# A change to a kernel

A Trainium2 kernel in raw Bass. Each change is traced through the code before it is run; then its result is given, and at the end why.

## The inputs

The reference program's inputs, by name, type and shape:

~~~text
L0_attn_x: float32 [2, 1024, 128]
L0_attn_Wq: float32 [128, 128]
L0_attn_Wk: float32 [128, 128]
L0_attn_Wv: float32 [128, 128]
L0_attn_Wo: float32 [128, 128]
L0_attn_lq1: float32 [4]
L0_attn_lk1: float32 [4]
L0_attn_lq2: float32 [4]
L0_attn_lk2: float32 [4]
L0_attn_rms_w: float32 [8]
L0_ffn_W_r: float32 [128, 128]
L0_ffn_W_k: float32 [128, 128]
L0_ffn_W_v: float32 [128, 128]
L0_ffn_mu_r: float32 [128]
L0_ffn_mu_k: float32 [128]
~~~

## The kernel

This version passes the check below. Parts that the changes do not touch are left out, as marked.

~~~python
import math
from contextlib import ExitStack
import concourse.bass as bass
from concourse import mybir
F32 = mybir.dt.float32
BF16 = mybir.dt.bfloat16
ALU = mybir.AluOpType
ACT = mybir.ActivationFunctionType
AX = mybir.AxisListType
P = 128
BANK = 512
HEADS = 16
D = P // HEADS // 2
VW = 2 * D
SUBS = 4
PAIR = 2
# ... lines 17 to 27 left out
MAX_UNITS = [
# ... lines 29 to 38 left out
NU = len(MAX_UNITS)
MSLOTS = 4
# ... lines 41 to 54 left out
NSEL = sum(map(len, DIAG))
SEL_BY = [sum(map(len, DIAG[: k + 1])) for k in range(NQ)]
BLOCKS_OF = [(0, 3), (1, 2)]
def sum_pieces(k):
    pieces = []
    for c, kb, col, w in QUADS[k]:
        first = 4 - w // P
        for ab, own in enumerate(BLOCKS_OF):
            blocks = [q for q in own if q >= first]
            if blocks:
# ... lines 65 to 76 stand in the diff
SUMS_SLOT = ex_slot(TURN_AT, 1) + 1
MAXIMA_SLOT = ex_slot(MAXIMA_AT, 1) + 1
RING = ex_slot(NQ - 1, 1) + 1
assert RING % EX_BANKS == 0
TILE_AT = {ex_slot(b, i): 2 * b + i for b in range(NQ) for i in range(2)}
def wait(eng, sem, value):
    if isinstance(value, int) and value <= 0:
        return
    eng.wait_ge(sem, value)
def build(nc, x, Wq, Wk, Wv, Wo, lq1, lk1, lq2, lk2, rms_w, W_r, W_k, W_v, mu_r, mu_k, out):
    B, S, _ = x.shape
    NB = S // P
    NT = B * NB
    NCH = NT * P // BANK
    GPB = 2 * HEADS // SUBS
    NG = B * GPB
    NSUB = NG * SUBS
    NPAIR = NSUB // PAIR
# ... lines 95 to 97 left out
    w_bounce = nc.dram_tensor("w_bounce", (HEADS, VW), F32, kind="Internal").ap()
# ... lines 99 to 104 left out
    HEAD = 2 * SUBS * D
# ... lines 106 to 108 left out
    with ExitStack() as ctx:
        def sb(name, shape, dt=F32):
            return ctx.enter_context(nc.sbuf_tensor(name, shape, dt))
# ... lines 112 to 135 left out
        q_chunks = sb("q_chunks", [STRIP - FILL, SUBS], BF16)
        k_chunks = sb("k_chunks", [STRIP - FILL, SUBS], BF16)
        q_fills = sb("q_fills", [STRIP - FILL, NB, SUBS, STRIP], BF16)
        k_fills = sb("k_fills", [STRIP - FILL, NB, SUBS, STRIP], BF16)
        mask_zero = sb("mask_zero", [P, SUBS, P], BF16)
        mask = sb("mask", [P, SUBS, P], BF16)
        pick = sb("pick", [P, SUBS, P], BF16)
        parts = [[sb(f"part_{w}{a}", [P, B, S], BF16) for a in range(3)] for w in "qk"]
        rest = sb("rest", [P, 4, BANK])
        v_all = sb("v_all", [P, NG * NB * 2 * VW])
        v_grp = [sb(f"v_grp{i}", [P, NB, 2, STRIP + VPAD]) for i in range(2)]
        qm = [sb(f"qm{i}", [P, S], BF16) for i in range(2)]
        km = [sb(f"km{i}", [P, S], BF16) for i in range(2)]
        qe = [sb(f"qe{i}", [P, S], BF16) for i in range(2)]
        ke = [sb(f"ke{i}", [P, S], BF16) for i in range(2)]
        max_strips, exp_strips = slice(PAIR * STRIP, P), slice(0, PAIR * STRIP)
        part_max = [sb(f"part_max{i}", [P, PAIR, NB * MSLOTS]) for i in range(2)]
        row_max = sb("row_max", [P, PAIR * NB])
        turn_max = sb("turn_max", [P, P // (PAIR * NB), PAIR * NB], BF16)
        max_rows = sb("max_rows", [2 * PAIR * NB, P], BF16)
# ... lines 156 to 164 stand in the diff
        sq4 = sb("sq4", [P, NB * 2, 4])
        sq2 = sb("sq2", [P, NB * 2, 2])
        sq1 = sb("sq1", [P, NB * 2])
        sq_eps = sb("sq_eps", [P, NB * 2])
        r_rms = sb("r_rms", [P, NB * 2])
        eps_tile = sb("eps_tile", [P, NB * 2])
        attn_n = sb("attn_n", [P, NB * NG * 2 * VW])
        ex = ctx.enter_context(nc.psum_tensor("ex", [P, EX_BANKS, BANK], F32))
        acc = ctx.enter_context(nc.psum_tensor("acc", [P, BANK], F32))
        mx = [ctx.enter_context(nc.psum_tensor(f"mx{i}", [P, 2, BANK], F32)) for i in range(2)]
# ... lines 175 to 179 left out
        pairs = o_scaled[:].rearrange("p (a s x) w -> p a s (x w)", s=2, x=4)
        attn_chunks = attn[:].rearrange("p (h i b c) w -> p c b h i w", h=2, i=2, b=2)
        r_rms_chunks = r_rms[:].rearrange("p (h i b c) -> p c b h i", h=2, i=2, b=2).unsqueeze(5)\
            .broadcast_to([P, 2, 2, 2, 2, VW])
        attn_blocks = attn_n[:].rearrange("p (c q n h w) -> p n c h q w", c=2, q=NB // 2, n=NG, h=2)
        half_pairs = o_scaled[:].rearrange("p (a s b c) w -> p c a s b w", s=2, b=2, c=2)
        attn_halves = attn[:].rearrange("p (a b c) w -> p c a b w", b=2, c=2)
        def attn_out(n, c, ab):
            first, last = BLOCKS_OF[ab]
            return attn_blocks[:, n, c, :, first:last + 1:last - first, :]
        def mx_of(n, pr, m):
            return mx[(m + pr) % 2]
        names = """x_in0 x_in1 wqk_in wv_in w_in small_in bounce_in rms_in
                   ident fills_set fills_in mask_set vpad_set xcol_set
                   xt_done xt_copied_a xt_copied_d proj_done hi_done rest_done mid_done lo_done
                   v_done v_copied_a v_copied_d wt_done mu_ready wt_scaled lam_dots lam_exped lam_done rms_done
                   rows_head rows_b0 rows_b1 qkm_in0 qkm_in1 qke_in0 qke_in1 max_rows_in v_grp_set parts_set
                   max_scored maxed combined max_split max_turned max_copied
                   scored exped masked summed acc_copied acc_turned o_stored
# ... lines 199 to 205 stand in the diff
        s_qke = [s["qke_in0"], s["qke_in1"]]
        def pair_of_chunks(t):
            return t[:].rearrange("p b t -> p (b t)").bitcast(F32).rearrange("p (c t) -> p c t", c=2)
        attnT, k_relu, k_act = map(pair_of_chunks, parts[0])
        r_tanh, z0 = map(pair_of_chunks, parts[1][0:2])
        y = xT[:].rearrange("p (t c) -> p t c", t=NT)
        z = y
        res = v_all[:].rearrange("p (t c) -> p t c", t=NT)
        st1 = sb("st1", [P, NT, 6])
        mv1 = sb("mv1", [P, NT, 2])
# ... lines 216 to 219 left out
        st2 = sb("st2", [P, NT, 6])
        mv2 = sb("mv2", [P, NT, 2])
        ve2 = sb("ve2", [P, NT])
        rs2 = sb("rs2", [P, NT])
        nm2 = sb("nm2", [P, NT])
        shift2 = sb("shift2", [P, NT])
        minus_half = sb("minus_half", [P, NB * 2])
        block = ctx.enter_context(nc.Block())
        def load_max_rows(sp, n, pr):
            wait(sp, s["max_scored"], NU * (n - 1))
            sp.dma_start(qm[pr][max_strips, :], q_pair[n]).then_inc(s_qkm[pr], 16)
            sp.dma_start(km[pr][max_strips, :], k_pair[n]).then_inc(s_qkm[pr], 16)
        def load_exp_rows(sp, n, pr):
            wait(sp, s["scored"], 2 * NQ * (n - 1))
            sp.dma_start(qe[pr][exp_strips, :], q_pair[n]).then_inc(s_qke[pr], 16)
            sp.dma_start(ke[pr][exp_strips, :], k_pair[n]).then_inc(s_qke[pr], 16)
        def place_maxima(sp, n, pr, visit):
            wait(sp, s_qke[pr], ROW_LOADS * (visit + 1))
            wait(sp, s["max_copied"], n + 1)
            for e in range(2):
                sp.dma_start(qe[pr][FILL + e:PAIR * STRIP:STRIP, :].rearrange("j (q t) -> j q t", t=P),
                             max_rows[PAIR * NB * e:PAIR * NB * (e + 1), :]).then_inc(s["max_rows_in"], 16)
# ... lines 242 to 251 left out
        def _(sp):
            sp.dma_start(x_tok[:, 0:NB, :], x_tiles[:, 0:NB, :]).then_inc(s["x_in0"], 16)
            sp.dma_start(x_tok[:, NB:NT, :], x_tiles[:, NB:NT, :]).then_inc(s["x_in1"], 16)
# ... lines 255 to 257 left out
            def fill_rows(b, done):
                subs = slice(NSUB // B * b, NSUB // B * (b + 1))
                for target, fill in ((q_rows, q_fill), (k_rows, k_fill)):
                    sp.dma_start(target[subs, FILL:STRIP, :],
                                 fill.unsqueeze(0).broadcast_to([NSUB // B, STRIP - FILL, S])).then_inc(done, 16)
# ... lines 263 to 265 left out
            for i, m in enumerate((mu_r, mu_k)):
                sp.dma_start(mu[:, i:i + 1], m.unsqueeze(1)).then_inc(s["small_in"], 16)
# ... lines 268 to 283 left out
            def pair(n, pr, g):
                if not isinstance(n, int) or n + 3 < NPAIR:
                    load_max_rows(sp, n + 3, 1 - pr)
                if not isinstance(n, int) or n + 1 < NPAIR:
                    place_maxima(sp, n + 1, 1 - pr, g + pr)
                if not isinstance(n, int) or n + 2 < NPAIR:
# ... lines 290 to 305 left out
            sp.dma_start(rms_col[:], w_bounce.rearrange("h w -> (h w)").unsqueeze(1)).then_inc(s["rms_in"], 16)
            sp.wait_ge(s["rows_b1"], 16 * (2 + 2 * len(TERMS)))
            with sp.Fori(1, NG // 2 - 1) as i:
                group(2 * i)
                group(2 * i + 1)
            group(NG - 2)
            group(NG - 1)
            for c in range(NCH):
                sp.wait_ge(s["out_ready"], c + 1)
                if c == NCH - 1:
                    sp.wait_ge(s["rest_ready"], 1)
# ... lines 317 to 319 left out
        def value_place(ch):
            b, kb = ch // 2, ch % 2 * 4
            return v_all[:].rearrange("p (b g k w) -> p b k g w", b=B, g=GPB, k=NB)[:, b, kb:kb + 4]
        v_view = v_all[:].rearrange("p (n k h w) -> p n k h w", n=NG, k=NB, h=2)
        @block.gpsimd
        def _(pool):
# ... lines 326 to 339 left out
            for i, (t, op, fill, base, by_row, by_chunk) in enumerate(fill_steps):
                pool.wait_ge(s["fills_set"], i + 2)
                pool.affine_select(out=t[:], in_=t[:], compare_op=op, fill=fill, base=base,
                                   pattern=[[by_chunk, SUBS]], channel_multiplier=by_row).then_inc(s["fills_set"], 1)
            for i, (t, chunks) in enumerate(((q_fills, q_chunks), (k_fills, k_chunks))):
                for h in range(2):
                    pool.wait_ge(s["fills_set"], 5 + 2 * i + h)
                    pool.tensor_copy(t[:, NB // 2 * h:NB // 2 * (h + 1)],
                                     chunks[:].unsqueeze(1).unsqueeze(3)
                                     .broadcast_to([STRIP - FILL, NB // 2, SUBS, STRIP])).then_inc(s["fills_set"], 1)
            for j in range(SUBS):
                rows = slice(STRIP * j, STRIP * (j + 1))
                pool.wait_ge(s["ident"], 5)
                wait(pool, s["mask_set"], 2 * j)
                pool.affine_select(out=mask[rows], in_=mask_zero[rows], compare_op=ALU.is_ge, fill=NEG, base=0,
                                   pattern=[[STRIP, SUBS], [-1, P]], channel_multiplier=1).then_inc(s["mask_set"], 1)
                pool.wait_ge(s["mask_set"], 2 * j + 1)
                pool.affine_select(out=pick[rows], in_=mask_zero[rows], compare_op=ALU.not_equal, fill=1.0, base=0,
                                   pattern=[[STRIP, SUBS], [-1, P]], channel_multiplier=1).then_inc(s["mask_set"], 1)
            pool.wait_ge(s["mask_set"], 2 * SUBS)
# ... lines 360 to 362 left out
            for i in range(2):
                pool.memset(v_grp[i][:, :, :, VPAD + VW:VPAD + VW + 1], 1.0).then_inc(s["vpad_set"], 1)
            pool.memset(x1T[:, :, 0:1], 0.0).then_inc(s["xcol_set"], 1)
            pool.memset(minus_half[:], -0.5).then_inc(s["half_set"], 1)
            pool.memset(eps_tile[:], VW * RMS_EPS).then_inc(s["half_set"], 1)
            pool.wait_ge(s["half_set"], 2)
            pool.wait_ge(s["vpad_set"], 4)
            def stage_values(n, par):
                if not isinstance(n, int) or n > 1:
                    pool.wait_ge(s["summed"], 2 * NQ * (n - 1)).then_inc(s["values_seen"], 1)
                pool.tensor_copy(v_grp[par][:, :, :, VPAD:VPAD + VW], v_view[:, n]).then_inc(s["v_grp_set"], 1)
            pool.wait_ge(s["v_copied_d"], 2)
            pool.wait_ge(s["v_copied_a"], 2)
            stage_values(0, 0)
# ... lines 377 to 408 stand in the diff
                                           ALU.mult).then_inc(s["attn_ready"], 1)
            def pair(g, par, pr):
                n = 2 * g + pr
                for k in range(NQ):
                    if DIAG[k]:
                        pool.wait_ge(s["exped"], 2 * NQ * n + 2 * k + 2).then_inc(s["quad_seen"], 1)
                    for col in DIAG[k]:
                        e = e_buf[:, k, :, col:col + P]
                        pool.affine_select(out=e, in_=e, compare_op=ALU.is_ge, fill=0.0, base=0,
                                           pattern=[[0, PAIR], [1, P]], channel_multiplier=-1)\
# ... lines 419 to 421 left out
                    if (pr, k) == (1, 2) and not (isinstance(g, int) and g + 1 >= NG):
                        stage_values(g + 1, 1 - par)
                    if isinstance(g, int) and g == NG - 1:
                        for stage, arg in beside.get((pr, k), []):
                            stage(arg)
                    if (pr, k) == (1, NORM_AT_LAST if isinstance(g, int) and g == NG - 1 else 2) \
                            and not (isinstance(g, int) and g == 0):
                        normalise(g - 1, 1 - par)
                        if isinstance(g, int) and g == NG - 1:
                            place_attn(g - 1)
            def group(g, par):
                pair(g, par, 0)
                pair(g, par, 1)
            def root_half(c):
                pool.wait_ge(s["half_steps"], 7 * c + 7)
                pool.tensor_tensor(r_rms[:, c::2], sq_eps[:, c::2], minus_half[:, c::2], ALU.pow)\
                    .then_inc(s["half_rooted"], 1)
            def root(ch, ve, rs, stats, rooted):
                pool.wait_ge(stats, 9 * ch + 9)
                tiles = slice(4 * ch, 4 * ch + 4)
                pool.tensor_tensor(rs[:, tiles], ve[:, tiles], minus_half[:, tiles], ALU.pow).then_inc(rooted, 1)
            def root_and_shift(ch, ve, rs, neg_mean, shift, stats, rooted, shifted):
                root(ch, ve, rs, stats, rooted)
                pool.wait_ge(rooted, ch + 1)
                tiles = slice(4 * ch, 4 * ch + 4)
                pool.tensor_tensor(shift[:, tiles], rs[:, tiles], neg_mean[:, tiles], ALU.mult).then_inc(shifted, 1)
            def root1(ch):
# ... lines 449 to 455 stand in the diff
                group(2 * i, 0)
                group(2 * i + 1, 1)
            group(NG - 2, 0)
            group(NG - 1, 1)
            for stage, arg in ((root_half, 1), (root1, 2), (root1, 3), (root2, 1), (root2, 2), (root2, 3)):
                stage(arg)
        @block.tensor
        def _(pe):
            def max_unit(g, pr, m):
# ... lines 465 to 467 left out
                if m == 0:
                    wait(pe, s_qkm[pr], ROW_LOADS * (g + 1))
                wait(pe, s["maxed"], NU * n + m - 1)
# ... lines 471 to 478 left out
                for c in range(4 if masked else 0):
                    for jj in range(PAIR):
# ... lines 481 to 483 left out
                        cols = mask[rows, c, own].unsqueeze(1).broadcast_to([STRIP, 4, STRIP])
# ... lines 485 to 488 left out
            def place_free(n, at):
                at -= EX_BANKS
                while True:
# ... lines 492 to 495 left out
                    if at in TILE_AT:
                        wait(pe, s["exped"], 2 * NQ * n + TILE_AT[at] + 1)
                        return
                    if at == SUMS_SLOT and not (isinstance(n, int) and n == 0):
                        wait(pe, s["o_stored"], n)
                        return
                    if at == MAXIMA_SLOT and not (isinstance(n, int) and n == NPAIR - 1):
                        wait(pe, s["max_copied"], n + 2)
                        return
                    at -= EX_BANKS
            def turn_maxima(n, bank):
                pe.wait_ge(s["max_split"], n + 1)
                pe.transpose(ex[:, bank, :].bitcast(BF16)[:, 0:P],
                             turn_max[:].rearrange("p e r -> p (e r)"), identb[:]).then_inc(s["max_turned"], 1)
            def score_burst(g, pr, b):
                n = 2 * g + pr
                if b == 0:
                    wait(pe, s_qke[pr], ROW_LOADS * (g + 1))
# ... lines 514 to 525 left out
            def sum_burst(g, par, pr, k):
                n = 2 * g + pr
                alone = isinstance(n, int) and n == NPAIR - 1
                if k == 0:
                    pe.wait_ge(s["v_grp_set"], g + 1)
                    wait(pe, s["acc_copied"], n)
# ... lines 532 to 534 left out
                for c, kb, ab, i, cols in sum_pieces(k):
# ... lines 536 to 539 left out
                    for jj in range(PAIR):
                        strip = slice(STRIP * (2 * jj + ab), STRIP * (2 * jj + ab + 1))
                        v = v_grp[par][:, kb, pr, shift:shift + STRIP]
# ... lines 543 to 550 left out
            def turn_sums(count, pr, turned):
                pe.wait_ge(s["acc_copied"], count)
                for i in range(2):
                    last = pe.transpose(turned[:, P * i:P * (i + 1)], o_rows[pr][:, P * i:P * (i + 1)], identf[:])
# ... lines 555 to 559 left out
            def project_qk(m):
                ch = m // 2
                wait(pe, s["rest_done"], m - 3)
# ... lines 563 to 598 left out
            pe.wait_ge(s["mask_set"], 2 * SUBS)
            pe.wait_ge(s["parts_set"], 3)
            for u in range(NU + EARLY):
                if u == 1:
                    pe.wait_ge(s["v_copied_a"], 2)
                max_unit(0, u // NU, u % NU)
                if u == 4:
                    pe.wait_ge(s["rest_done"], 2 * NCH)
                    turn_weights()
                if u == NU + 3:
                    turn_maxima(0, 2)
            pe.wait_ge(s["wt_scaled"], 1)
            attn_tiles = attn_n[:].rearrange("p (q b e) -> p b q e", q=NB, b=B)
# ... lines 612 to 618 stand in the diff
                    t = 4 * ch + i
                    last = pe.transpose(main[ch][:, P * i:P * (i + 1)], attn_tiles[:, t // NB, t % NB, :],
                                        identf[:])
                last.then_inc(s["a_turned"], 1)
            def project(ch):
                pe.wait_ge(s["rms_done"], 2)
                pe.wait_ge(s["a_copied"], ch + 1)
                for i in range(4):
                    last = pe.matmul(main[ch][:, P * i:P * (i + 1)], attnT[:, ch % 2, P * i:P * (i + 1)],
                                     wo_scaled[:], start=True, stop=True)
# ... lines 629 to 665 left out
            beside = {(0, 1): [(turn_attn, 0)], (0, 2): [(turn_attn, 1)], (0, 3): [(project, 0)],
                      (0, 4): [(project, 1)], (0, 7): [(turn_x1, 0)], (0, 8): [(turn_x1, 1)],
                      (1, 1): [(ffn_k, 0)], (1, 2): [(ffn_r, 0)], (1, 4): [(ffn_o, 0)]}
            def pair(g, par, pr):
                static = isinstance(g, int)
                n = 2 * g + pr
                nxt, prev = (g + pr, 1 - pr), (g - 1 + pr, 1 - pr)
                for b in range(NQ):
                    m = b + EARLY
                    if m < NU and not (static and n + 1 >= NPAIR):
                        max_unit(*nxt, m)
                    if m >= NU and not (static and n + 2 >= NPAIR):
                        max_unit(g + 1, pr, m - NU)
                    score_burst(g, pr, b)
                    if b == MAXIMA_AT and not (static and n + 1 >= NPAIR):
                        place_free(n, MAXIMA_SLOT)
                        turn_maxima(n + 1, MAXIMA_SLOT % EX_BANKS)
                    if b == TURN_AT and not (static and n == 0):
                        place_free(n, SUMS_SLOT)
                        turn_sums(n, 1 - pr, ex[:, SUMS_SLOT % EX_BANKS, 0:HALF])
                    if b == HALF_AT and static and n == NPAIR - 1:
                        turn_sums(NPAIR, pr, acc[:, 0:HALF])
                    if b >= LAG:
                        sum_burst(g, par, pr, b - LAG)
                    elif not (static and n == 0):
                        sum_burst(prev[0], par if pr == 1 else 1 - par, 1 - pr, NQ - LAG + b)
                    if static and g == NG - 1:
                        for stage, ch in beside.get((pr, b), []):
                            stage(ch)
            def group(g, par):
                pair(g, par, 0)
                pair(g, par, 1)
            group(0, 0)
            group(1, 1)
            with pe.Fori(1, NG // 2 - 1) as i:
                group(2 * i, 0)
                group(2 * i + 1, 1)
            group(NG - 2, 0)
            group(NG - 1, 1)
            sum_burst(NG - 1, 1, 1, NQ - 4)
            sum_burst(NG - 1, 1, 1, NQ - 3)
            sum_burst(NG - 1, 1, 1, NQ - 2)
            sum_burst(NG - 1, 1, 1, NQ - 1)
            turn_sums(NPAIR + 1, 0, last_acc)
# ... lines 710 to 725 left out
        def _(act):
# ... lines 727 to 729 left out
            def copy_maxima(n, bank):
                wait(act, s["max_rows_in"], 32 * n)
                act.wait_ge(s["max_turned"], n + 1)
                nc.scalar.copy(max_rows[:], ex[:, bank, :].bitcast(BF16)[0:2 * PAIR * NB, 0:P])\
# ... lines 734 to 771 left out
            for i in range(2):
                src = acc[:, P * i:P * (i + 1)]
                nc.scalar.activation(w_cur[:, i, :], src, ACT.Copy, scale=mu[:, i:i + 1])
                nc.scalar.activation(w_prev[:, i, :], src, ACT.Copy, scale=mu1[:, i:i + 1])
                last = nc.scalar.copy(w_both[:, i, :], src)
            last.then_inc(s["wt_scaled"], 1)
            copy_maxima(0, 2)
            def take_sums(n, pr):
                act.wait_ge(s["summed"], NQ * (n + 1))
                wait(act, s["acc_turned"], n - 1)
# ... lines 782 to 788 stand in the diff
            def take_half(c):
                act.wait_ge(s["summed"], NQ * (NPAIR - 1) + (FIRST_HALF if c == 0 else NQ))
                act.wait_ge(s["acc_turned"], NPAIR - 1)
                nc.scalar.copy(o_rows[1 - c][:], acc[:, 0:HALF] if c == 0 else last_acc)\
# ... lines 793 to 799 stand in the diff
            def copy_attn(ch):
                act.wait_ge(s["a_turned"], ch + 1)
                nc.scalar.copy(attnT[:, ch % 2, :], main[ch]).then_inc(s["a_copied"], 1)
            def copy_x1(ch):
                b, t0 = ch * BANK // S, ch * BANK % S
                act.wait_ge(s["x1_turned"], ch + 1)
                nc.scalar.copy(x1T[:, b, 1 + t0:1 + t0 + BANK], main[ch]).then_inc(s["x1_copied"], 1)
            def relu_k(ch):
                act.wait_ge(s["k_scored"], ch + 1)
                nc.scalar.activation(k_relu[:, ch % 2, :], main[ch], ACT.Relu).then_inc(s["k_relued"], 1)
            def gate_r(ch):
                act.wait_ge(s["r_scored"], ch + 1)
                nc.scalar.activation(r_tanh[:, ch % 2, :], side[ch], ACT.Tanh, scale=0.5).then_inc(s["r_gated"], 1)
# ... lines 813 to 818 left out
                last.then_inc(ready, 1)
            def apply2(ch, count=4):
                apply_norm(z, rs2, shift2, res, ch, s["shifted2"], s["out_ready"], count)
            beside = {(0, 1): [(copy_attn, 0)], (0, 2): [(copy_attn, 1)], (0, 7): [(copy_x1, 0)],
                      (0, 8): [(copy_x1, 1)], (1, 1): [(relu_k, 0)], (1, 2): [(gate_r, 0)]}
            def pair(g, par, pr):
                static = isinstance(g, int)
                n = 2 * g + pr
                for b in range(NQ):
                    if not (static and n == 0):
# ... lines 829 to 837 stand in the diff
                        nc.scalar.activation(e_buf[:, b, i, :], ex[:, ex_slot(b, i) % EX_BANKS, :],
                                             ACT.Exp).then_inc(s["exped"], 1)
                    if b == MAXIMA_AT and not (static and n + 1 >= NPAIR):
                        copy_maxima(n + 1, MAXIMA_SLOT % EX_BANKS)
                    if b == TURN_AT and not (static and n == 0):
                        store_sums(g - 1 + pr, par if pr == 1 else 1 - par, 1 - pr,
                                   ex[:, SUMS_SLOT % EX_BANKS, 0:HALF])
                    if static and g == NG - 1:
                        for stage, ch in beside.get((pr, b), []):
                            stage(ch)
            def group(g, par):
                pair(g, par, 0)
                pair(g, par, 1)
            group(0, 0)
            group(1, 1)
            with act.Fori(1, NG // 2 - 1) as i:
                group(2 * i, 0)
                group(2 * i + 1, 1)
            group(NG - 2, 0)
            group(NG - 1, 1)
            take_half(1)
            store_half(1)
            copy_attn(2)
            relu_k(1)
            gate_r(1)
            copy_attn(3)
            apply2(0)
            copy_x1(2)
# ... lines 866 to 876 stand in the diff
                dve.wait_ge(s["xt_done"], ch + 1)
                nc.vector.tensor_copy(xT[:, BANK * ch:BANK * (ch + 1)], wide[ch]).then_inc(s["xt_copied_d"], 1)
            def remainder(m):
                dve.wait_ge(s["hi_done"], m + 1)
                wait(dve, s["lo_done"], m - 3)
                hi = parts[m % 2][0][:].rearrange("p b t -> p (b t)")[:, BANK * (m // 2):BANK * (m // 2 + 1)]
                nc.vector.scalar_tensor_tensor(out=rest[:, m % 4, :], in0=narrow[m % 4],
                                               scalar=SCALE if m % 2 == 0 else 1.0, in1=hi, op0=ALU.mult,
                                               op1=ALU.subtract).then_inc(s["rest_done"], 1)
            def low(m):
# ... lines 887 to 890 left out
            def lambda_dots():
                dve.wait_ge(s["small_in"], 16 * 6)
                nc.vector.tensor_tensor(lam_prod[:], lam_in[:, 0:2, :], lam_in[:, 2:4, :], ALU.mult)\
                    .then_inc(s["lam_dots"], 1)
                dve.wait_ge(s["lam_dots"], 1)
                nc.vector.tensor_reduce(lam_sum[:], lam_prod[:], AX.X, ALU.add).then_inc(s["lam_dots"], 1)
                nc.vector.tensor_scalar(mu1[:], mu[:], -1.0, 1.0, ALU.mult, ALU.add).then_inc(s["mu_ready"], 1)
            def lambda_pairs():
                dve.wait_ge(s["lam_exped"], 1)
                nc.vector.scalar_tensor_tensor(out=lam_neg[:], in0=lam_exp[:, 1:2], scalar=-LAMBDA_INIT,
                                               in1=lam_exp[:, 0:1], op0=ALU.add, op1=ALU.subtract)\
                    .then_inc(s["lam_done"], 1)
                dve.wait_ge(s["lam_done"], 1)
                lam_view = lam_pair[:].rearrange("p (a s x) -> p s a x", s=2, x=4)
                nc.vector.memset(lam_view[:, 0], 1.0).then_inc(s["lam_paired"], 1)
                nc.vector.tensor_copy(lam_view[:, 1], lam_neg[:].unsqueeze(2).broadcast_to([P, NB * SUBS // 8, 4]))\
                    .then_inc(s["lam_paired"], 1)
            for i in range(2):
                nc.vector.memset(part_max[i][:], NEG).then_inc(s["parts_set"], 1)
            nc.vector.memset(turn_max[:, 2:], 0.0).then_inc(s["parts_set"], 1)
# ... lines 911 to 920 left out
                nc.vector.tensor_copy(value_place(ch), wide[ch].rearrange("p (k g w) -> p k g w", k=4, g=GPB))\
                    .then_inc(s["v_copied_d"], 1)
            def max_unit(g, pr, m):
                n = 2 * g + pr
                _, _, (a, at, step) = MAX_UNITS[m]
                dve.wait_ge(s["max_scored"], NU * n + m + 1)
                if m == 0:
                    wait(dve, s["combined"], 2 * (n - 1))
                target = part_max[pr][:, :, at:at + step * (a - 1) + 1:step]
                nc.vector.tensor_reduce(target, mx_of(n, pr, m)[:].rearrange("p s (a b) -> p s a b", a=a),
# ... lines 931 to 942 stand in the diff
                    .then_inc(s["max_split"], 1)
            remainder(4)
            remainder(5)
            low(4)
            remainder(6)
            low(5)
# ... lines 949 to 955 stand in the diff
                    step(*args)
# ... lines 957 to 967 stand in the diff
                m = b + EARLY
                if m < NU:
                    max_unit(g + pr, 1 - pr, m)
                elif not (static and n + 2 >= NPAIR):
                    max_unit(g + 1, pr, m - NU)
# ... lines 973 to 983 stand in the diff
                        burst(g, par, pr, b)
            group(0, 0)
            group(1, 1)
            with dve.Fori(1, NG // 2 - 1) as i:
# ... lines 988 to 994 stand in the diff
                    nc.vector.bn_stats(st[:, 4 * ch + i, :], src[:, 4 * ch + i, :]).then_inc(stats, 1)
                if between is not None:
                    between()
                dve.wait_ge(stats, 9 * ch + 4)
                for i in range(4):
                    nc.vector.bn_aggr(mv[:, 4 * ch + i, :], st[:, 4 * ch + i, :]).then_inc(stats, 1)
                dve.wait_ge(stats, 9 * ch + 8)
                tiles = slice(4 * ch, 4 * ch + 4)
                if nm is not None:
                    nc.vector.tensor_scalar(nm[:, tiles], mv[:, tiles, 0], -1.0, None, ALU.mult)
                nc.vector.tensor_scalar(ve[:, tiles], mv[:, tiles, 1], LN_EPS, None, ALU.add).then_inc(stats, 1)
            def apply_norm(src, mv, rs, dst, ch, rooted, ready, first=0):
                dve.wait_ge(rooted, ch + 1)
                for i in range(first, 4):
                    t = 4 * ch + i
                    last = nc.vector.tensor_scalar(dst[:, t, :], src[:, t, :], mv[:, t, 0:1], rs[:, t:t + 1],
                                                   ALU.subtract, ALU.mult)
                last.then_inc(ready, 1)
            def apply1(ch):
                apply_norm(y, mv1, rs1, x1, ch, s["rooted1"], s["x1_ready"])
            def apply2(ch, first):
                apply_norm(z, mv2, rs2, res, ch, s["rooted2"], s["rest_ready"], first)
            def norm_attn(ch, between=None):
                dve.wait_ge(s["a_projected"], ch + 1)
                nc.vector.tensor_tensor(y[:, 4 * ch:4 * ch + 4, :], main[ch].rearrange("p (t c) -> p t c", t=4),
                                        x_tok[:, 4 * ch:4 * ch + 4, :], ALU.add).then_inc(s["y_added"], 1)
                dve.wait_ge(s["y_added"], ch + 1)
                norm_stats(y, st1, mv1, ve1, None, ch, s["stats1"], between)
            def mix_x(ch):
# ... lines 1024 to 1026 left out
                wait(dve, s["x_mixed"], 2 * ch)
# ... lines 1028 to 1030 left out
                for i in (1, 0):
                    nc.vector.scalar_tensor_tensor(out=x_mixed[ch][:, i, :], in0=x_step[:], scalar=mu[:, i:i + 1],
                                                   in1=past, op0=ALU.mult, op1=ALU.add).then_inc(s["x_mixed"], 1)
            def square_k(ch):
                dve.wait_ge(s["k_relued"], ch + 1)
                nc.vector.tensor_tensor(k_act[:, ch % 2, :], k_relu[:, ch % 2, :], k_relu[:, ch % 2, :], ALU.mult)\
                    .then_inc(s["k_squared"], 1)
            def gate_ffn(ch):
                dve.wait_ge(s["o_scored"], ch + 1)
                dve.wait_ge(s["r_gated"], ch + 1)
# ... lines 1041 to 1061 stand in the diff
                                        r_lam[:, c::2].unsqueeze(2).broadcast_to([P, NB * SUBS // 2, VW]),
                                        ALU.mult).then_inc(s["half_steps"], 1)
                seen(3)
                nc.vector.tensor_tensor(attn_halves[:, c], half_pairs[:, c, :, 0], half_pairs[:, c, :, 1], ALU.add)\
                    .then_inc(s["half_steps"], 1)
                seen(4)
                nc.vector.tensor_tensor(attn_sq[:, c::2], attn[:, c::2], attn[:, c::2], ALU.mult)\
                    .then_inc(s["half_steps"], 1)
                seen(5)
                nc.vector.tensor_reduce(sq1[:, c::2], attn_sq[:, c::2], AX.X, ALU.add).then_inc(s["half_steps"], 1)
                seen(6)
                nc.vector.tensor_scalar(sq_eps[:, c::2], sq1[:, c::2], VW * RMS_EPS, None, ALU.add)\
                    .then_inc(s["half_steps"], 1)
            def place_half(c):
                dve.wait_ge(s["half_rooted"], c + 1)
                for ab in range(2):
                    nc.vector.tensor_tensor(attn_out(NG - 1, c, ab), attn_chunks[:, c, ab], r_rms_chunks[:, c, ab],
                                            ALU.mult).then_inc(s["attn_ready"], 1)
            dve.wait_ge(s["rms_in"], 16)
            nc.vector.tensor_scalar(rms_scaled[:], rms_col[:], (1.0 - LAMBDA_INIT) * VW ** 0.5, None, ALU.mult)\
                .then_inc(s["rms_done"], 1)
            dve.wait_ge(s["rms_done"], 1)
            dve.wait_ge(s["w_in"], 16 * 4)
            nc.vector.tensor_scalar(wo_scaled[:], wo_sb[:], rms_scaled[:], None, ALU.mult).then_inc(s["rms_done"], 1)
# ... lines 1086 to 1092 stand in the diff
            square_k(0)
            gate_ffn(0)
            norm_ffn(0)
            normalise_half(0)
            place_half(0)
            normalise_half(1)
            norm_attn(2, lambda: place_half(1))
            square_k(1)
            apply1(2)
            norm_attn(3)
            gate_ffn(1)
            apply1(3)
# ... lines 1105 to 1115 stand in the diff
def kernel(**inputs):
    import numpy as _np
    import concourse.bacc as _bacc
    from concourse import mybir as _mybir
    from concourse.bass_utils import run_bass_kernel_spmd as _run
    nc = _bacc.Bacc("TRN2", target_bir_lowering=False, num_devices=1)
    arrays, args = {}, []
    for name in _INS:
        a = _np.ascontiguousarray(inputs[name])
        arrays[f"in_{name}"] = a
# ... lines 1126 to 1131 left out
~~~

## The check

Each version is built for the chip and then run in the instruction-level simulator with its race detector on. The run must end, and the outputs must be finite and agree with the reference within bounds. A version can fail by a data race, a semaphore race, a deadlock, NaN or inf, wrong values, a read of memory that it has not written, or a refusal by the build. The simulator fills memory that was never written with NaN and refuses most reads of bytes that still belong to an earlier tile.

## Change 1, to the kernel above

~~~diff
--- before.py
+++ after.py
@@ -65,12 +65,13 @@
                 cols = [col + P * (q - first) for q in blocks]
                 pieces.append((c, kb, ab, 2 - len(blocks), cols))
     return pieces
-EARLY = 8
+EARLY = 7
 assert EARLY < NU
-TAKE_AT, TURN_AT, MAXIMA_AT, INVERT_AT = 3, 7, 5, 2
+TAKE_AT, TURN_AT, MAXIMA_AT = 3, 7, 5
 LAG = 4
 NORM_AT_LAST = 0
 HALF_AT = LAG + FIRST_HALF
+NORM_STEPS = 13
 EX_BANKS = 3
 def ex_slot(b, i):
     return 2 * b + i + 2 * (b > TURN_AT) + (b > MAXIMA_AT)
@@ -156,9 +157,12 @@
         e_buf = sb("e_buf", [P, NQ, PAIR, BANK])
         o_rows = [sb(f"o_rows{i}", [P, HALF]) for i in range(2)]
         o_tok = [sb(f"o_tok{i}", [P, NB * SUBS, VW + 1]) for i in range(2)]
-        r_den = [sb(f"r_den{i}", [P, NB * SUBS]) for i in range(2)]
+        r_den = sb("r_den", [P, NB * SUBS])
         lam_pair = sb("lam_pair", [P, NB * SUBS])
         r_lam = sb("r_lam", [P, NB * SUBS])
+        den_both = sb("den_both", [P, NB * 2])
+        den_eps = sb("den_eps", [P, NB * 2])
+        eps_den = sb("eps_den", [P, NB * 2])
         o_scaled = sb("o_scaled", [P, NB * SUBS, VW])
         attn = sb("attn", [P, NB * 2, VW])
         attn_sq = sb("attn_sq", [P, NB * 2, VW])
@@ -199,7 +203,7 @@
                    normed_d attn_ready a_turned a_copied a_projected y_added stats1 x1_ready
                    x1_turned x1_copied x_stepped x_mixed k_scored r_scored k_relued r_gated k_squared o_scored z_scaled z_ready
                    stats2 rooted1 rooted2 half_set half_steps half_rooted shifted2 quad_seen
-                   den_inverted values_seen norm_seen norm_steps lam_paired out_ready rest_ready
+                   values_seen norm_seen norm_steps lam_paired out_ready rest_ready
                    out_stored""".split()
         s = {n: sem(n) for n in names}
         s_qkm = [s["qkm_in0"], s["qkm_in1"]]
@@ -377,32 +381,44 @@
             pool.wait_ge(s["lam_paired"], 2)
             def normalise(n, par):
                 def seen(i):
-                    wait(pool, s["norm_steps"], 9 * n + i)
-                pool.wait_ge(s["den_inverted"], n + 1).then_inc(s["norm_seen"], 1)
-                pool.tensor_tensor(r_lam[:], r_den[par][:], lam_pair[:], ALU.mult).then_inc(s["norm_steps"], 1)
+                    wait(pool, s["norm_steps"], NORM_STEPS * n + i)
+                tok = o_tok[par][:].rearrange("p (a s x) w -> p s a x w", s=2, x=4)
+                scaled = o_scaled[:].rearrange("p (a s x) w -> p s a x w", s=2, x=4)
+                lam = lam_pair[:].rearrange("p (a s x) -> p s a x", s=2, x=4)[:, 1]
+                by_lam = r_lam[:, 0:NB * 2].rearrange("p (a x) -> p a x", x=4)
+                both = den_both[:].rearrange("p (a x) -> p a x", x=4)
+                den = [tok[:, i, :, :, VW] for i in range(2)]
+                wide_den = [d.unsqueeze(3).broadcast_to([P, NB // 2, 4, VW]) for d in (by_lam, den[1])]
+                pool.wait_ge(s["o_stored"], 2 * n + 2).then_inc(s["norm_seen"], 1)
+                pool.tensor_tensor(by_lam, den[0], lam, ALU.mult).then_inc(s["norm_steps"], 1)
+                pool.tensor_tensor(scaled[:, 0], tok[:, 0, :, :, 0:VW], wide_den[1], ALU.mult)\
+                    .then_inc(s["norm_steps"], 1)
+                pool.tensor_tensor(both, den[0], den[1], ALU.mult).then_inc(s["norm_steps"], 1)
                 seen(1)
-                pool.tensor_tensor(o_scaled[:], o_tok[par][:, :, 0:VW],
-                                   r_lam[:].unsqueeze(2).broadcast_to([P, NB * SUBS, VW]),
-                                   ALU.mult).then_inc(s["norm_steps"], 1)
-                seen(2)
+                pool.tensor_tensor(scaled[:, 1], tok[:, 1, :, :, 0:VW], wide_den[0], ALU.mult)\
+                    .then_inc(s["norm_steps"], 1)
+                seen(3)
+                pool.tensor_tensor(den_eps[:], den_both[:], eps_tile[:], ALU.mult).then_inc(s["norm_steps"], 1)
+                seen(5)
+                pool.tensor_tensor(eps_den[:], den_eps[:], den_both[:], ALU.mult).then_inc(s["norm_steps"], 1)
                 pool.tensor_tensor(attn[:].rearrange("p (a x) w -> p a (x w)", x=4), pairs[:, :, 0],
                                    pairs[:, :, 1], ALU.add)\
                     .then_inc(s["norm_steps"], 1)
-                seen(3)
+                seen(7)
                 pool.tensor_tensor(attn_sq[:], attn[:], attn[:], ALU.mult).then_inc(s["norm_steps"], 1)
-                seen(4)
+                seen(8)
                 pool.tensor_tensor(sq4[:], attn_sq[:, :, 0:4], attn_sq[:, :, 4:8], ALU.add)\
                     .then_inc(s["norm_steps"], 1)
-                seen(5)
+                seen(9)
                 pool.tensor_tensor(sq2[:], sq4[:, :, 0:2], sq4[:, :, 2:4], ALU.add).then_inc(s["norm_steps"], 1)
-                seen(6)
+                seen(10)
                 pool.tensor_tensor(sq1[:], sq2[:, :, 0], sq2[:, :, 1], ALU.add).then_inc(s["norm_steps"], 1)
-                seen(7)
-                pool.tensor_tensor(sq_eps[:], sq1[:], eps_tile[:], ALU.add).then_inc(s["norm_steps"], 1)
+                seen(11)
+                pool.tensor_tensor(sq_eps[:], sq1[:], eps_den[:], ALU.add).then_inc(s["norm_steps"], 1)
             def place_attn(n):
-                wait(pool, s["norm_steps"], 9 * n + 8)
+                wait(pool, s["norm_steps"], NORM_STEPS * n + 12)
                 pool.tensor_tensor(r_rms[:], sq_eps[:], minus_half[:], ALU.pow).then_inc(s["norm_steps"], 1)
-                pool.wait_ge(s["norm_steps"], 9 * n + 9).then_inc(s["norm_seen"], 1)
+                pool.wait_ge(s["norm_steps"], NORM_STEPS * (n + 1)).then_inc(s["norm_seen"], 1)
                 for c in range(2):
                     for ab in range(2):
                         pool.tensor_tensor(attn_out(n, c, ab), attn_chunks[:, c, ab], r_rms_chunks[:, c, ab],
@@ -449,7 +465,7 @@
                 root(ch, ve1, rs1, s["stats1"], s["rooted1"])
             def root2(ch):
                 root_and_shift(ch, ve2, rs2, nm2, shift2, s["stats2"], s["rooted2"], s["shifted2"])
-            beside = {(0, 2): [(root1, 0)], (0, 7): [(root1, 1)], (1, 7): [(root2, 0)], (1, 8): [(root_half, 0)]}
+            beside = {(0, 2): [(root1, 0)], (0, 3): [(root1, 1)], (1, 3): [(root2, 0)], (1, 8): [(root_half, 0)]}
             group(0, 0)
             group(1, 1)
             with pool.Fori(1, NG // 2 - 1) as i:
@@ -612,7 +628,7 @@
             def turn_attn(ch):
                 pe.wait_ge(s["attn_ready"], (4 * GPB, 4 * GPB, 4 * NG - 2, 4 * NG)[ch])
                 if ch == 0:
-                    pe.wait_ge(s["maxed"], NU * NPAIR)
+                    pe.wait_ge(s["maxed"], NU * NPAIR - 1)
                 if ch == 3:
                     pe.wait_ge(s["z_scaled"], 1)
                 for i in range(4):
@@ -782,7 +798,7 @@
                 nc.scalar.copy(o_rows[pr][:], acc[:, 0:HALF]).then_inc(s["acc_copied"], 1)
             def store_sums(g, par, pr, turned):
                 act.wait_ge(s["acc_turned"], 2 * g + pr + 1)
-                wait(act, s["norm_steps"], 9 * (g - 1))
+                wait(act, s["norm_steps"], NORM_STEPS * (g - 1))
                 nc.scalar.copy(o_tok[par][:, 16 * pr:16 * (pr + 1), :],
                                turned.rearrange("p (a w) -> p a w", w=VPAD)[:, :, 0:VW + 1])\
                     .then_inc(s["o_stored"], 1)
@@ -793,7 +809,7 @@
                     .then_inc(s["acc_copied"], 1)
             def store_half(c):
                 act.wait_ge(s["acc_turned"], NPAIR + c)
-                act.wait_ge(s["norm_steps"], 9 * (NG - 2))
+                act.wait_ge(s["norm_steps"], NORM_STEPS * (NG - 2))
                 turned = (acc[:, 0:HALF] if c == 0 else last_acc).rearrange("p (a c w) -> p c a w", c=2, w=VPAD)
                 nc.scalar.copy(o_tok[1][:, 16:32].rearrange("p (a c) w -> p c a w", c=2)[:, c],
                                turned[:, c, :, 0:VW + 1]).then_inc(s["o_stored"], 1)
@@ -829,9 +845,9 @@
                         act.wait_ge(s["summed"], NQ * (n - 1) + b + 1)
                     if b == HALF_AT and static and n == NPAIR - 1:
                         take_half(0)
-                    if b == HALF_AT + 1 and static and n == NPAIR - 1:
-                        store_half(0)
                     for i in range(PAIR):
+                        if (b, i) == (HALF_AT, 1) and static and n == NPAIR - 1:
+                            store_half(0)
                         if (b, i) == (TAKE_AT, 1) and not (static and n == 0):
                             take_sums(n - 1, 1 - pr)
                         act.wait_ge(s["scored"], 2 * NQ * n + 2 * b + i + 1)
@@ -866,11 +882,11 @@
             relu_k(2)
             gate_r(2)
             copy_x1(3)
-            apply2(1)
             relu_k(3)
             gate_r(3)
+            apply2(1)
             apply2(2)
-            apply2(3, 2)
+            apply2(3, 1)
         @block.vector
         def _(dve):
             def copy_x(ch):
@@ -931,12 +947,10 @@
                                         AX.X, ALU.max).then_inc(s["maxed"], 1)
             def combine(n, par):
                 dve.wait_ge(s["maxed"], NU * (n + 1))
-                nc.vector.tensor_reduce(row_max[:], part_max[par][:].rearrange("p j (q i) -> p (j q) i", i=MSLOTS),
-                                        AX.X, ALU.max).then_inc(s["combined"], 1)
-            def split_high(n):
-                dve.wait_ge(s["combined"], 2 * n + 1)
+                blocks = part_max[par][:].rearrange("p j (q i) -> p (j q) i", i=MSLOTS)
+                nc.vector.tensor_reduce(row_max[:], blocks, AX.X, ALU.max).then_inc(s["combined"], 1)
                 wait(dve, s["max_turned"], n)
-                nc.vector.tensor_copy(turn_max[:, 0], row_max[:]).then_inc(s["combined"], 1)
+                nc.vector.tensor_reduce(turn_max[:, 0], blocks, AX.X, ALU.max).then_inc(s["combined"], 1)
             def split_low(n):
                 dve.wait_ge(s["combined"], 2 * n + 2)
                 nc.vector.tensor_tensor(turn_max[:, 1], row_max[:], turn_max[:, 0], ALU.subtract)\
@@ -949,7 +963,7 @@
             remainder(7)
             dve.wait_ge(s["parts_set"], 3)
             late = {0: [(low, 6)], 1: [(low, 7)],
-                    NU: [(combine, 0, 0)], NU + 1: [(split_high, 0)], NU + 2: [(split_low, 0)]}
+                    NU: [(combine, 0, 0)], NU + 1: [(split_low, 0)]}
             for u in range(NU + EARLY):
                 max_unit(0, u // NU, u % NU)
                 for step, *args in late.get(u, []):
@@ -957,11 +971,6 @@
                 if u == 4:
                     lambda_dots()
             lambda_pairs()
-            def invert(n, par):
-                dve.wait_ge(s["o_stored"], 2 * n + 2)
-                wait(dve, s["norm_steps"], 9 * (n - 1))
-                nc.vector.reciprocal(r_den[par][:], o_tok[par][:, :, VW])\
-                    .then_inc(s["den_inverted"], 1)
             def burst(g, par, pr, b):
                 static = isinstance(g, int)
                 n = 2 * g + pr
@@ -973,11 +982,7 @@
                 if m == NU:
                     combine(n + 1, 1 - pr)
                 if m == NU + 1:
-                    split_high(n + 1)
-                if m == NU + 2:
                     split_low(n + 1)
-                if (pr, b) == (1, INVERT_AT) and not (static and g == 0):
-                    invert(g - 1, 1 - par)
             def group(g, par):
                 for pr in range(PAIR):
                     for b in range(NQ):
@@ -988,7 +993,7 @@
                 group(2 * i, 0)
                 group(2 * i + 1, 1)
             group(NG - 2, 0)
-            for b in range(NU - EARLY + 3):
+            for b in range(NU - EARLY + 2):
                 burst(NG - 1, 1, 0, b)
             def norm_stats(src, st, mv, ve, nm, ch, stats, between=None):
                 for i in range(4):
@@ -1041,21 +1046,21 @@
                 nc.vector.scalar_tensor_tensor(out=z0[:, ch % 2, :], in0=r_tanh[:, ch % 2, :], scalar=1.0,
                                                in1=main[ch], op0=ALU.add, op1=ALU.mult)\
                     .then_inc(s["z_scaled"], 1)
-            def norm_ffn(ch):
+            def norm_ffn(ch, between=None):
                 dve.wait_ge(s["z_scaled"], ch + 1)
                 nc.vector.tensor_tensor(z[:, 4 * ch:4 * ch + 4, :], z0[:, ch % 2, :].rearrange("p (t c) -> p t c", t=4),
                                         x1[:, 4 * ch:4 * ch + 4, :], ALU.add).then_inc(s["z_ready"], 1)
                 dve.wait_ge(s["z_ready"], ch + 1)
-                norm_stats(z, st2, mv2, ve2, nm2, ch, s["stats2"])
+                norm_stats(z, st2, mv2, ve2, nm2, ch, s["stats2"], between)
             def normalise_half(c):
                 def seen(i):
                     dve.wait_ge(s["half_steps"], 7 * c + i)
                 dve.wait_ge(s["o_stored"], NPAIR + c)
                 if c == 0:
                     dve.wait_ge(s["attn_ready"], 4 * (NG - 1))
-                nc.vector.reciprocal(r_den[1][:, c::2], o_tok[1][:, c::2, VW]).then_inc(s["half_steps"], 1)
+                nc.vector.reciprocal(r_den[:, c::2], o_tok[1][:, c::2, VW]).then_inc(s["half_steps"], 1)
                 seen(1)
-                nc.vector.tensor_tensor(r_lam[:, c::2], r_den[1][:, c::2], lam_pair[:, c::2], ALU.mult)\
+                nc.vector.tensor_tensor(r_lam[:, c::2], r_den[:, c::2], lam_pair[:, c::2], ALU.mult)\
                     .then_inc(s["half_steps"], 1)
                 seen(2)
                 nc.vector.tensor_tensor(o_scaled[:, c::2], o_tok[1][:, c::2, 0:VW],
@@ -1086,7 +1091,6 @@
             norm_attn(0)
             norm_attn(1)
             apply1(0)
-            invert(NG - 2, 0)
             apply1(1)
             mix_x(0)
             mix_x(1)
@@ -1105,11 +1109,10 @@
             square_k(2)
             norm_ffn(1)
             gate_ffn(2)
-            norm_ffn(2)
-            square_k(3)
+            norm_ffn(2, lambda: square_k(3))
             gate_ffn(3)
             norm_ffn(3)
-            apply2(3, 2)
+            apply2(3, 1)
 _INS = ["L0_attn_x", "L0_attn_Wq", "L0_attn_Wk", "L0_attn_Wv", "L0_attn_Wo", "L0_attn_lq1", "L0_attn_lk1",
         "L0_attn_lq2", "L0_attn_lk2", "L0_attn_rms_w", "L0_ffn_W_r", "L0_ffn_W_k", "L0_ffn_W_v",
         "L0_ffn_mu_r", "L0_ffn_mu_k"]
~~~

### Trace

1. Hunks in order.
- Constants: `EARLY` 8 to 7, `INVERT_AT` gone, `NORM_STEPS = 13`.
- Buffers: `r_den` becomes one tile; `den_both`, `den_eps`, `eps_den` ([P, 16] F32) are new.
- Semaphore `den_inverted` is removed.
- Pool `normalise`: division replaced by cross-multiplication, 12 steps plus the `pow`; `place_attn` uses 13.
- Pool `beside` moves root1(1) and root2(0). PE `turn_attn` waits `NU * NPAIR - 1`.
- ACT: `store_sums` and `store_half` use `NORM_STEPS`; `store_half(0)` moves one tile earlier; tail `apply2` order and count change.
- DVE: `split_high` is folded into `combine`; `invert` is removed; the final burst loop has +2; `norm_ffn` gains `between`; `apply2(3, 1)`.

2. Step counts in `normalise`. Increments: by_lam 1, scaled0 2, both 3, scaled1 4, den_eps 5, eps_den 6, attn 7, attn_sq 8, sq4 9, sq2 10, sq1 11, sq_eps 12; `pow` in `place_attn` 13. `wait_ge` on base 13n gives n=0: 0..13, n=1: 13..26. `place_attn` waits 13n+12 and then 13(n+1). Totals agree.

3. Are the waits inside sufficient? Pool completions are in order per core, and in `normalise`, whose operands all start at partition 0, a partition is served by its own core. scaled1 reads by_lam (step 1): seen(1). den_eps reads den_both (step 3): seen(3). eps_den reads den_eps (step 5): seen(5). attn reads scaled0 (2) and scaled1 (4), covered by seen(5), since both precede step 5 on the same in-order queue. attn_sq: seen(7). sq4: seen(8). sq2: seen(9). sq1: seen(10). sq_eps: seen(11), which also covers eps_den (6). All reads are covered.

4. Algebra. With o1, o2 unnormalised and d0, d1 the denominators, scaled0 = o1·d1 and scaled1 = o2·d0·lam, so attn = d0·d1·(o1/d0 + lam·o2/d1). The sum of squares scales by (d0d1)², and eps_den = eps·(d0d1)². `eps_tile` holds VW*RMS_EPS, the same constant as the vector path. The normalised result is unchanged. Here lam = `lam_pair` slot s=1 = `lam_neg`, carrying the sign. In range terms, the maxima are subtracted, so a row's denominator lies between about 1 and S=1024 (NB=8), and the square times the square stays far under fp32's limit. If maxima are approximate, d stays near that range. Finite.

5. Shapes. `o_tok` is [P, 32, VW+1]; "(a s x)" with s=2, x=4 gives a=4. `tok[:, 0, :, :, VW]` is [P, 4, 4]; `lam` [P,4,4]; `by_lam` from `r_lam[:, 0:16]` is [P,4,4]; `both` [P,4,4]; wide_den is [P, NB//2=4, 4, VW], matching `scaled[:, 0]` [P,4,4,VW]. `pairs` groups "p a s (x w)" over the same a, s, x, so pairs[:, :, 0] is scaled[:, 0]. `tok[:, 0, :, :, 0:VW]` is three free dims (4, 4, VW), with the outer steps 8(VW+1) and VW+1. The vector path's flat layout "c::2" on 32 rows is unaffected. Operands are all SBUF F32, legal on Pool.

6. Does the initial memory hold? `eps_tile` is set before `half_set` 2, waited before use; both memsets increment the same semaphore, and the wait of 2 covers both. `lam_pair` is covered by the kept `pool.wait_ge(s["lam_paired"], 2)`. `o_tok[par]` is now read by Pool directly after `o_stored >= 2n+2`.

7. Release of `o_tok`. Formerly `store_sums` waited 9(g-1): all of normalise(g-2). Now 13(g-1), i.e. normalise g-2 completed including `pow`, whose reads of o_tok end at step 4. `o_tok[par]` for g was last read by normalise(g-2). `store_half` uses 13(NG-2): group NG-1 has par 1 and the last user is NG-3, whose steps end at 13(NG-2). Good. The pow for each n: in the regular loop `normalise(g-1)` and, for the last group only, an explicit `place_attn(g-1)`; others lie in the omitted lines around 419-421, where the place of `place_attn` is not printed. The old code had the same shape of count, 9 with pow as the ninth, so a static index only changes by the constant. Any `9 *` use in the omitted lines would be unchanged text; the diff shows no such hunk, and the printed uses of norm_steps all moved.

8. Writers of o_scaled, attn, sq_eps versus earlier reads. normalise(n) step 2 writes `o_scaled` while attn add of n-1 finished before `pow` n-1; pool waits `norm_steps` 13n before the end of place_attn(n-1). `by_lam` overwrites r_lam, last read by step 4 of n-1. attn at step 7 overwrites data read by place_attn(n-1)'s four multiplies, earlier Pool instructions on the same partitions. The wait `seen(1)`, for a Pool step issued after those multiplies, covers that, as before the change. `den_both` at step 3 was last read at step 6 of n-1. Closed.

9. Half path on DVE. `normalise_half(0)` writes `r_den`, `r_lam`, `o_scaled`, `attn` after `attn_ready >= 4*(NG-1)`. Those increments come from place_attn(NG-2), which waits for step 13 of NG-2, so all of Pool's uses have ended. `r_den` now has only DVE as a user. The reciprocal for half 0 and half 1 touches c::2 columns, disjoint.

10. Does `attn_ready` get there? place_attn(NG-2) runs on Pool at (pr,k)=(1, NORM_AT_LAST=0) in the last group. Pool there waits `o_stored >= 2(NG-2)+2`; store_sums for pair 2(NG-2)+1 = NPAIR-3 runs at ACT pair NPAIR-2, b=7. That precedes pair NPAIR-1. No cycle.

11. Pool `beside` at pr=0: (0,2) root1(0), (0,3) root1(1). root1(1) needs stats1 18, from DVE norm_attn(1), which needs PE project(1) at (0,4). Pool reaching (0,3) stalls there until PE (0,4). Pool diagonal selects after it (k≥3 quads) wait. Does PE reach (0,4) without Pool? At b=4, PE does `sum_burst(k=0)` needing `masked` for quad 0 only. `project(1)` needs a_copied(2) from ACT at (0,2). ACT (0,2) exp is done before its stage. DVE norm_attn(1) follows `burst` 0..NU-EARLY+1 of the last group.

12. NU is not printed, so those bursts need a bound. Each `maxed` wait depends on PE max_unit. PE at n=NPAIR-2, burst b runs m=b+7 < NU only; static n+2>=NPAIR stops the rest. combine at m==NU, so b=NU-7; split_low at b=NU-6; the range NU-EARLY+2 = NU-5 covers b 0..NU-6. Good. PE's last unit is at b=NU-8; `turn_maxima` at b=5 needs max_split n+2. PE (0,1) `turn_attn(0)` waits `maxed >= NU*NPAIR-1`.

13. When is that reached? PE before turn_attn(0) at b=1 has issued m=7 and m=8 for the last pair. The total NU*NPAIR-1 requires units through m=NU-2 to be reduced. With NU=10, m=9 is issued at b=2, so at b=1 units 0..8 are issued: NU-1 of them. With the old EARLY=8, m=8,9 were issued by b=1, all NU, consistent with `NU * NPAIR`. So NU=10, and the -1 fits exactly. With NU=9 the old count would also be met, so this is plausible rather than proven.

14. The reason for the wait: turn_attn(0) writes `main[0]`, whose bank is in omitted lines, presumably one of `mx`. With one unit, m=9, still to be scored at b=2 into mx[(9+1)%2]=mx[0], main[ch] must not share it, or must be ordered. Last pair is pr=1: m=8 uses mx[1], m=7 mx[0], m=9 mx[0]. Is unit 7, 8 drained? The wait for NU-1 covers m=8 on mx[1], and PE's m=9 itself waits maxed NU*n+8. If main[0] were in mx[0], unit 9 would overwrite transposes at b=2.

15.  The value of NU in steps 13 and 14 proves wrong. `mx_of` uses (m+pr)%2, and the wait `NU * n + m - 1` leaves one unit in flight, so consecutive units must alternate tiles across a pair boundary; this needs NU odd. `RING % EX_BANKS == 0` with RING = 2·NQ+3 gives NQ=9 (21). Bursts 0..NQ-1 with EARLY units carried over must cover one pair's units, so NU=NQ=9.

16. Rerun with 9. PE at last-pair bursts: m=7 at b=0, m=8 at b=1, so all nine are issued before `turn_attn(0)`. The wait of NU*NPAIR-1 leaves only m=8 possibly still being read by DVE, in mx[(8+1)%2]=mx[1]; m=7 in mx[0] is drained. `turn_attn(0)` and `turn_attn(1)` (b=2) are thus ordered against mx[0] only. If `main[0]` and `main[1]` are the two banks of mx[0], nothing collides. If `main[1]` lay in mx[1], a PE write could meet a DVE read. The definition is among the lines left out; this stays open. Combine falls at b=2, split_low at b=3, and `range(NU - EARLY + 2)` = 4 covers both.

17. `combine` rewrite. Increments stay two per pair: `combined` 2n+1, 2n+2. `part_max` is now read by both reductions, and max_unit's `2 * (n - 1)` means both reductions of pair n-2 are over. `turn_max` is rewritten after `max_turned >= n`. A max rounded to bf16 equals the rounded max, and max does no summation. split_low waits 2n+2, covering row_max. Prologue: combine at u=9, split_low at u=10; PE's `turn_maxima(0, 2)` is at u=12 of 16. No cycle.

18. ACT `store_half(0)` now sits before the exp of (HALF_AT, 1). It needs `acc_turned` NPAIR, issued by PE after score_burst(HALF_AT). Tile (HALF_AT, 1) needs a ring slot three back, which is an exp, a sum store or a maxima copy already issued by ACT. take_half(0) precedes it at i-loop entry. No deadlock.

19. Pool (1,3) root2(0) waits for PE's ffn_o(0) at (1,4), whose sum_burst needs only quad 0 masked. DVE needs root1(1), done at (0,3). No cycle.

20. ACT tail: gate_r(3) overwrites r_tanh[:, 1], which gate_ffn(1) reads; formerly apply2(1) stood in front. The printed DVE order has gate_ffn(1) before `apply1(3)`, and copy_x1(3) on ACT follows turn_x1(3), which consumes x1; relu_k(3) likewise follows square_k(1). turn_x1's own wait is left out, though its data come from apply1(3). `square_k(3)` moved into norm_ffn(2) overwrites k_act[:, 1] after gate_ffn(2), whose `o_scored` 3 follows ffn_o(1) on in-order PE. ffn_k(3) issues without needing norm_ffn(2) in any printed line. apply2(3): ACT writes tile 12, DVE 13 to 15; `rest_ready` covers the latter.

21. Weighing: counts, shapes, buffer reuse and ring order all close. The riskiest new access is the transposes into `main[0..1]` beside DVE's read of the last maxima unit, closed by `pe.wait_ge(s["maxed"], NU * NPAIR - 1)` provided they lie in mx[0]. A PSUM race there is the leading alternative. A pass is the forecast.

Verdict before the run: it passes the check (chance of passing: 77 in 100).

### Result

The version failed with a data race.

~~~text
PsumBankConflict: PSUM bank conflict (core 0): PE WRITE(ex) and the earlier Activation READ(ex) both use PSUM bank 2, partitions 0-31, and nothing orders them: the earlier instruction is Activation instruction #710 and engine PE is only synchronized with Activation instructions through #709.
Prior Instruction I-4595 : ACT TensorCopy wait:S[norm_steps]>=182 out=[dt.float32@o_tok1_set:[[288, 128], [1, 144]]] in=[dt.float32@ex_set+1024:[[1536, 128], [16, 16], [1, 9]]]  update:S[o_stored]++1
Current Instruction I-3488 :  PE Matmult wait:S[o_stored]>=31 out=[dt.float32@ex_set+1024:[[1536, 128], [1, 384]]] in=[dt.bfloat16@qe1_set+33408:[[1024, 26], [1, 384]], dt.bfloat16@ke1_set+33408:[[1024, 26], [1, 128]]] start_tensor_calc=True stop_tensor_calc=False tile_size=(32, 128) tile_position=(32, 0) 
~~~

## Trying a fix

PE instruction I-3488 waits `o_stored` >= 31 and writes `ex` bank 2, while Activation #710 (I-4595) still reads it. That reader writes `o_tok1` under `norm_steps` >= 182 = 13 * 14, so it is `store_sums(15, 1, 0, ...)` for pair 30, reading slot 17 (17 % 3 = 2). The writer is score tile (8, 1), slot 20, whose `place_free` waits `n` = 31. The change puts `store_half(0)` at (`HALF_AT`, 1). `FIRST_HALF` is not printed, but likely 3, so `HALF_AT` is 7, equal to `TURN_AT`. Then `store_half(0)` raises `o_stored` from 30 to 31 before the `store_sums` that ends burst 7. The repair makes PE count both stores in the last pair: `NPAIR`. Moving the store back would also do, but would drop the earlier store. Pool's wait for 30 and DVE's waits from `NPAIR` stay right.

~~~diff
--- before.py
+++ after.py
@@ -514,5 +514,5 @@
                         return
                     if at == SUMS_SLOT and not (isinstance(n, int) and n == 0):
-                        wait(pe, s["o_stored"], n)
+                        wait(pe, s["o_stored"], NPAIR if isinstance(n, int) and n == NPAIR - 1 else n)
                         return
                     if at == MAXIMA_SLOT and not (isinstance(n, int) and n == NPAIR - 1):
~~~

Value 32 needs both Activation stores, and the sums store is the later one, so slot 17 is read before slot 20 is written. No cycle appears: `store_half(0)` needs `acc_turned` 32, which PE gives in burst 7, ahead of tile (8, 1). Both stores need `norm_steps` 182 already. The remaining risk is a second fault hidden so far: an unprinted wait on `o_stored`, or `turn_attn` beside the last maxima read. Chance of passing: 82 in 100.

The patched version passed the check.

The run confirms that count 32 orders tile (8, 1) after the sums store; it was not run on a chip. This cures the fault, keeps the early half store and makes PE wait for no more than it must, since the sums store, which PE needs, is the second of the two on ACT. `FIRST_HALF` = 3 was a guess at a left-out line. "`norm_steps` >= 182 = 13 * 14, so it is `store_sums`" is not enough: `store_half` waits for 182 too; the `ex` source and the 144 contiguous elements decide.

## Why change 1 failed

A counting wait names a number, not an instruction: count n protects the sums of pair n - 1 only while nothing else on ACT raises `o_stored` before that store. Formerly the half store stood at `b == HALF_AT + 1`, after burst 7's `store_sums`.

`HALF_AT` = 7 can be supported from printed lines. With nine bursts likely, the old position needs at most 7. At 6 or less, `take_half(0)` would wait for PE's turn in burst 7, which follows tile (7, 1), and that tile needs the exp of (6, 0), issued after `take_half(0)`.

The code decides the order. The PSUM page of the Trainium skill says such a PE write and ScalarE read, if simultaneous, raise `PSUM_COLLISION`; a PE write that lands first also destroys the sums. A result on the chip can therefore be wrong (not run).

The trace in hindsight. Step 18 stopped short. It asked only whether the moved `store_half(0)` could deadlock and closed with "No deadlock", which is true. It assumed that the position of an `o_stored` increment among other `o_stored` increments did not matter. Listing the two incrementers in ACT order for pair 31, and then the PE consumer `wait(pe, s["o_stored"], n)`, would have exposed the fault. `normalise_half`, which wanted 32, was indifferent to the order, but `place_free` was not. Step 10's count of 30 is reached before the last pair, so the move does not touch it.

Step 13's NU=10 was false and step 15 replaced it. Step 15's divisibility test alone does not force NQ=9, since 6 and 12 also satisfy it; the stage at `(1, 8)` excludes 6. Step 11's "k≥3 quads" should read k≥4, since Pool runs the stage at `(0, 3)` after any selects of quad 3; its conclusion stands.

Step 21 named a PSUM race at `turn_attn` as the alternative, a different place. Its claim that counts and ring order all close was false, because of the count in `place_free`. The patched version leaves the wait in `turn_attn` alone and passed.

To carry over. When an instruction that increments a shared counting semaphore moves past another incrementer on the same engine, list every waiter's count and check which increment now satisfies it, as with `o_stored` in `place_free`.
